# Keeping the second layer norm's rows in SBUF for the routing scatter, with a new block-1 buffer layout and a split prefix sum

A Trainium2 kernel in raw Bass, reviewed for correctness before it was run.

## The reference

~~~python
import numpy as np
import jax
import jax.numpy as jnp
def _softmax(x, axis=-1):
    return jax.nn.softmax(x, axis=axis)
def _gelu(x):
    return jax.nn.gelu(x, approximate=True)
def _silu(x):
    return jax.nn.silu(x)
def _sigmoid(x):
    return jax.nn.sigmoid(x)
def _layernorm(x, axis=-1, eps=1e-05):
    m = jnp.mean(x, axis=axis, keepdims=True)
    v = jnp.var(x, axis=axis, keepdims=True)
    return (x - m) / jnp.sqrt(v + eps)
def _scatter_add(tgt, idx, src, axis=0):
    return tgt.at[idx].add(src)
def _segment_sum(src, seg, n):
    return jax.ops.segment_sum(src, seg, n)
kernel_name = 'mk_flamingo_gated_d1_seqx_r4_4b00b1'
def setup_inputs(seed: int=0):
    np.random.seed(seed)
    _w = jnp.asarray
    def _rec_inputs():
        import jax
        import jax.numpy as jnp
        _rk = jax.random.key(seed)
        x = -0.0002928 + 1 * jax.random.normal(jax.random.fold_in(_rk, 1), (8, 256, 512), jnp.float32)
        _lenS = 256 - jax.random.randint(jax.random.fold_in(_rk, 7), (8,), 0, max(1, 256 // 4) + 1, jnp.int32)
        _lenS2 = 256 - jax.random.randint(jax.random.fold_in(_rk, 8), (8,), 0, max(1, 256 // 4) + 1, jnp.int32)
        fside_S2_0 = -0.00337071 + 1.01897 * jax.random.normal(jax.random.fold_in(_rk, 11), (256,), jnp.float32)
        _ctx_2048P = jax.random.normal(jax.random.fold_in(_rk, 12), (8, 16, 512), jnp.float32)
        _ctx_2048c = jax.random.dirichlet(jax.random.fold_in(_rk, 512), 0.3 * jnp.ones((16,), jnp.float32), (8, 256))
        _ctx_2048t = jnp.einsum('bsk,bkd->bsd', _ctx_2048c, _ctx_2048P)
        _ctx_2048t = _ctx_2048t * jax.lax.rsqrt(jnp.mean(jnp.square(_ctx_2048t)) + 1e-12) * 0.953939
        ctx_2048 = 0.000675642 + 1.00031 * (_ctx_2048t + 0.3 * jax.random.normal(jax.random.fold_in(_rk, 612), (8, 256, 512), jnp.float32))
        _g = jax.random.normal(jax.random.fold_in(_rk, 9001), (2, 1), jnp.float32)
        _g = jnp.sign(_g) * jnp.maximum(jnp.abs(_g), 1.0) + (_g == 0) * 1.0
        g_xattn = _g[0]
        g_ffn = _g[1]
        return (x, fside_S2_0, ctx_2048, g_xattn, g_ffn)
    x, fside_S2_0, ctx_2048, g_xattn, g_ffn = _rec_inputs()
    def _L0_xattn_setup():
        import jax, jax.numpy as jnp
        import numpy as np
        key = jax.random.key(seed)
        ks = jax.random.split(key, 5)
        B, D, L, NH = (2, 256, 512, 8)
        H = D // NH
        return {'v': jax.random.normal(ks[0], (B, D, L), jnp.float32), 'k': jax.random.normal(ks[1], (H, L), jnp.float32) * 0.1, 'bias': jax.random.normal(ks[2], (D,), jnp.float32), 'x1': jax.random.normal(ks[3], (B, D, L), jnp.float32), 'x2': jax.random.normal(ks[4], (B, D, L), jnp.float32), 'num_heads': NH}
    _L0_xattn_all = _L0_xattn_setup()
    _L0_xattn_in = {k: v for k, v in _L0_xattn_all.items() if k in ('k',)}
    del _L0_xattn_all
    def _L0_ffn_setup():
        import jax, jax.numpy as jnp
        import numpy as np
        SEQ, BS, H, I, E = (512, 4, 512, 1024, 8)
        key = jax.random.key(seed)
        ks = jax.random.split(key, 5)
        s = 0.02
        return {'hidden_states': jax.random.normal(ks[0], (SEQ, BS, H), dtype=jnp.float32), 'router_w': jax.random.normal(ks[1], (H, E), dtype=jnp.float32) * s, 'gate_w': jax.random.normal(ks[2], (E, H, I), dtype=jnp.float32) * s, 'up_w': jax.random.normal(ks[3], (E, H, I), dtype=jnp.float32) * s, 'down_w': jax.random.normal(ks[4], (E, I, H), dtype=jnp.float32) * s}
    _L0_ffn_all = _L0_ffn_setup()
    _L0_ffn_in = {k: v for k, v in _L0_ffn_all.items() if k in ('router_w', 'gate_w', 'up_w', 'down_w')}
    del _L0_ffn_all
    return {'x': x, 'fside_S2_0': fside_S2_0, 'ctx_2048': ctx_2048, 'g_xattn': g_xattn, 'g_ffn': g_ffn, 'L0_xattn_k': _L0_xattn_in['k'], 'L0_ffn_router_w': _L0_ffn_in['router_w'], 'L0_ffn_gate_w': _L0_ffn_in['gate_w'], 'L0_ffn_up_w': _L0_ffn_in['up_w'], 'L0_ffn_down_w': _L0_ffn_in['down_w']}
def reference(x, fside_S2_0, ctx_2048, g_xattn, g_ffn, L0_xattn_k, L0_ffn_router_w, L0_ffn_gate_w, L0_ffn_up_w, L0_ffn_down_w):
    import jax
    import jax.numpy as jnp
    def _L0_xattn_ref(v, k, bias, x1, x2, num_heads):
        import jax, jax.numpy as jnp
        import numpy as np
        B, D, L = v.shape
        H = D // num_heads
        fft_size = 2 * L
        vr = v.reshape(B, H, num_heads, L)
        x1r = x1.reshape(B, H, num_heads, L)
        x2r = x2.reshape(B, H, num_heads, L)
        kv = vr[:, :, :, None, :] * x2r[:, :, None, :, :]
        k_f = jnp.fft.rfft(k.astype(jnp.float32), n=fft_size)
        y = jnp.fft.irfft(jnp.fft.rfft(kv, n=fft_size) * k_f[None, :, None, None, :], n=fft_size)[..., :L]
        skip = bias.astype(jnp.float32).reshape(H, num_heads)[None, :, :, None, None]
        y = y + kv * skip
        out = jnp.einsum('bhijl,bhil->bhjl', y, x1r)
        return out.reshape(B, D, L)
    def _L0_ffn_ref(hidden_states, router_w, gate_w, up_w, down_w):
        import jax, jax.numpy as jnp
        import numpy as np
        SEQ, BS, H, I, E = (512, 4, 512, 1024, 8)
        router_logits = jnp.einsum('sbh,he->sbe', hidden_states, router_w)
        routing_indices = jnp.argmax(router_logits, axis=-1)
        routing_weights = jax.nn.sigmoid(jnp.max(router_logits, axis=-1))
        out = jnp.zeros_like(hidden_states)
        for e in range(E):
            mask = (routing_indices == e)[..., None]
            g = jnp.einsum('sbh,hi->sbi', hidden_states, gate_w[e])
            u = jnp.einsum('sbh,hi->sbi', hidden_states, up_w[e])
            y = jnp.einsum('sbi,ih->sbh', jax.nn.silu(g) * u, down_w[e])
            out = out + jnp.where(mask, y, jnp.zeros((), out.dtype))
        return out
    x = x + jnp.tanh(g_xattn[0]) * _L0_xattn_ref(_layernorm(x, axis=-1), L0_xattn_k, fside_S2_0, ctx_2048, ctx_2048, 8)
    x = x + jnp.tanh(g_ffn[0]) * _L0_ffn_ref(_layernorm(x, axis=-1), L0_ffn_router_w, L0_ffn_gate_w, L0_ffn_up_w, L0_ffn_down_w)
    return x
_drawn_inputs = setup_inputs
def setup_inputs(seed=0):
    import zlib
    import numpy as np
    out = dict(_drawn_inputs(seed))
    spreads = {}
    factors = {'L0_ffn_router_w': 4.076,
     'L0_ffn_gate_w': 3.901,
     'L0_ffn_up_w': 3.817,
     'L0_ffn_down_w': 3.818}
    for name, (base, spread) in spreads.items():
        noise = np.random.default_rng([zlib.crc32(name.encode()), seed]).standard_normal(out[name].shape)
        drawn = base * np.exp(spread * noise) if base else spread * noise
        out[name] = jnp.asarray(drawn.astype(out[name].dtype))
    for name, factor in factors.items():
        out[name] = (out[name] * factor).astype(out[name].dtype)
    return out
~~~

## The kernel before

This version passed the check below.

Parts that the change does not touch are left out, as marked.

~~~python
import concourse.bass as bass
from concourse import mybir
from contextlib import ExitStack
def flamingo_layer_kernel(
    nc: bass.Bass,
    x_rows: bass.AP,
    ctx_cols: bass.AP,
    skip: bass.AP,
    g_xattn: bass.AP,
    g_ffn: bass.AP,
    k: bass.AP,
    router_w: bass.AP,
    gate_w: bass.AP,
    up_w: bass.AP,
    down_w: bass.AP,
    out: bass.AP,
):
    f32 = mybir.dt.float32
    f32r = mybir.dt.float32r
    i32 = mybir.dt.int32
    ALU = mybir.AluOpType
    ACT = mybir.ActivationFunctionType
    AX = mybir.AxisListType.X
    P = 128
    G, _, L = x_rows.shape
    H = k.shape[0]
    J = 8
    NB = P // (2 * J)
    LB = L // P
    COL = NB * J * J
    E, _, I = gate_w.shape
    IB = I // P
    TILES = G + E - 1
    EPS = 1e-5
    assert 2 * (G - 2) >= TILES + 2
    NOBODY = 2 * G * P
    KPAD = P + L
    CH = 4
    CW = LB * I // CH
    MW = CH * CW
    kpad = nc.dram_tensor("kpad", [H, KPAD], f32)
    strips = nc.dram_tensor("strips", [H, P, L], f32)
    x2_dram = nc.dram_tensor("x2_dram", [G, P, L], f32)
    xn2_dram = nc.dram_tensor("xn2_dram", [G, P, L], f32)
    sorted_x = nc.dram_tensor("sorted_x", [2 * (G - 2) * P, L + 1], f32)
    base = (nc.sbuf_base + 31) // 32 * 32
    place = [base]
    def put(name, shape, dt=f32, at=None):
        size = 4
        for n in shape[1:]:
            size *= n
        size = (size + 31) // 32 * 32
        if at is None:
            at = place
        t = nc.alloc_sbuf_tensor_at(name, shape, dt, offset=at[0])
        at[0] += size
        return t
    ident = put("ident", [P, P])
    ones = put("ones", [P, P])
# ... lines 60 to 74 left out
    stats = put("stats", [P, 6])
    mv1 = put("mv1", [P, 2])
    ve1 = put("ve1", [P, 1])
    sd1 = put("sd1", [P, 1])
    rs1 = put("rs1", [P, 1])
    mv2 = put("mv2", [P, 2])
    ve2 = put("ve2", [P, 1])
    sd2 = put("sd2", [P, 1])
    rs2 = put("rs2", [P, 1])
    raw = put("raw", [P, CH, CW])
    gate_at = place[0]
    gate = put("gate", [P, 4 * MW], f32r)
    place[0] += 4 * G
    up_at = place[0]
    up = put("up", [P, 4 * MW], f32r)
    down_at = place[0]
    down_hi = put("down_hi", [P, MW], f32r)
    down_lo = put("down_lo", [P, MW], f32r)
    xs = put("xs", [P, L + 1])
    xT_raw = put("xT_raw", [P, LB * P])
    xT_hi = put("xT_hi", [P, LB, P], f32r)
    xT_lo = put("xT_lo", [P, LB, P], f32r)
    hid = put("hid", [P, I])
    mid = put("mid", [P, I])
    hT_hi = put("hT_hi", [P, IB, P], f32r)
    hT_lo = put("hT_lo", [P, IB, P], f32r)
    ys = put("ys", [P, L])
    x2s = put("x2s", [P, L])
    id_next = put("id_next", [P, 1])
    id_held = put("id_held", [P, 1])
    id_rows = put("id_rows", [P, 1], i32)
    att = [gate_at]
    kv = put("kv", [P, 2, LB * COL], f32, att)
    kv_hi = put("kv_hi", [P, 2, 2, LB * COL], f32r, att)
    kv_lo = put("kv_lo", [P, 2, 2, LB * COL], f32r, att)
    prod = put("prod", [P, 2, J + 1, LB * P], f32, att)
    t_raw = put("t_raw", [P, 2, L], f32, att)
    t_hi = put("t_hi", [P, 2, 2, L], f32r, att)
    t_lo = put("t_lo", [P, 2, 2, L], f32r, att)
    x_in = put("x_in", [P, 2, L], f32, att)
    x_res = put("x_res", [P, 2, L], f32, att)
    xn = put("xn", [P, L], f32, att)
    xn2 = put("xn2", [P, L], f32, att)
    xn2T = put("xn2T", [P, LB, P], f32, att)
    vT = put("vT", [P, 2, LB * P], f32, att)
    cT = put("cT", [P, 2, LB * P], f32, att)
    cK = put("cK", [P, 2, LB * P], f32, att)
    vc = put("vc", [P, LB * P], f32, att)
    skip_b = put("skip_b", [P, G * 2 * J], f32, att)
    skip_w = put("skip_w", [P, LB * NB, 2], f32, att)
    router = put("router", [P, LB, E], f32, att)
    fill = put("fill", [P, L + 1], f32, att)
    rt = [up_at + 2 * MW * 4]
    xn_all = put("xn_all", [P, G, L + 1], f32, [gate_at + 2 * MW * 4])
    best = put("best", [P, G], f32, rt)
    hot = put("hot", [P, G, E], f32, rt)
    cand = put("cand", [P, G, E], f32, rt)
    pick = put("pick", [P, G], f32, rt)
    scan_a = put("scan_a", [P, G, E], f32, rt)
    scan_b = put("scan_b", [P, G, E], f32, rt)
    total = put("total", [P, G, E], f32, rt)
    over = put("over", [P, E, G], f32, rt)
    n_tiles = put("n_tiles", [P, E], f32, rt)
    ends = [put(f"ends{n}", [P, E], f32, rt) for n in range(4)]
    used = put("used", [P, E], f32, rt)
    ranks = [put(f"ranks{n}", [P, E], f32, rt) for n in range(4)]
    base_e = put("base_e", [P, E], f32, rt)
    pos_f = put("pos_f", [P, G], f32, rt)
    match = put("match", [P, E, E], f32, rt)
    match2 = put("match2", [P, E, E], f32, rt)
    sel_e = put("sel_e", [P, E], f32, rt)
    sel_end = put("sel_end", [P, E], f32, rt)
    last_q = put("last_q", [P, E], f32, rt)
    past = put("past", [P, TILES, E], f32, rt)
    tq_f = put("tq_f", [P, TILES], f32, rt)
    ctx = ExitStack()
    with ctx:
        def sem(name):
            return ctx.enter_context(nc.semaphore(name))
        psum = [ctx.enter_context(nc.psum_tensor(f"bank{n}", [P, 512], f32)) for n in range(4)]
        pairs = [ctx.enter_context(nc.psum_tensor(f"pair{n}", [P, 1024], f32)) for n in range(2)]
# ... lines 156 to 159 left out
        log_bank = pairs[1][:, 512:512 + E]
        s_const = sem("s_const")
        s_kzero = sem("s_kzero")
        s_kcopy = sem("s_kcopy")
        s_strip = [sem(f"s_strip{n}") for n in range(4)]
        s_zfill = sem("s_zfill")
        s_small = sem("s_small")
        s_tanh = sem("s_tanh")
        s_x = [sem(f"s_x{n}") for n in range(2)]
        s_c = [sem(f"s_c{n}") for n in range(2)]
        s_cK = [sem(f"s_cK{n}") for n in range(2)]
        s_r = [sem(f"s_r{n}") for n in range(2)]
        s_t = sem("s_t")
        s_x2st = [sem(f"s_x2st{n}") for n in range(2)]
        s_xnst = sem("s_xnst")
        s_wraw = [sem(f"s_wraw{n}") for n in range(CH)]
        s_whi = sem("s_whi")
        s_var1 = sem("s_var1")
        s_sd1 = sem("s_sd1")
        s_xn = sem("s_xn")
        s_vtr = sem("s_vtr")
        s_vT = sem("s_vT")
        s_thi = sem("s_thi")
        s_tlo = sem("s_tlo")
# ... lines 184 to 196 left out
        s_sd2 = sem("s_sd2")
        s_xn2 = sem("s_xn2")
        s_x2tr = sem("s_x2tr")
        s_xn2T = sem("s_xn2T")
# ... lines 201 to 204 left out
        def wait(eng, s, value):
            if isinstance(value, int) and value <= 0:
                return
            eng.wait_ge(s, value)
        def stages(eng, body):
# ... lines 210 to 215 left out
            body(G - 1, 1, G // 2 - 1)
        def blk(g, size=1):
            if isinstance(g, int):
                return slice(g * size, (g + 1) * size)
# ... lines 220 to 231 left out
        GATE, UP, DOWN = range(3)
        def load_matrix(eng, kind, e, before=None, q_before=0):
            for c in range(CH):
                if before is not None:
                    eng.wait_ge(s_ready[before], q_before * CH + (c + 1))
                eng.dma_start(raw_chunk(kind, c), weight_chunk(kind, e, c)).then_inc(s_wraw[c], 16)
        def slot_parts(kind, slot, c):
# ... lines 239 to 241 left out
            o = slot * 2 * MW + c * CW
            return w[:, o:o + CW], w[:, o + MW:o + MW + CW]
        with nc.Block() as block:
            @block.sync
            def _(eng):
                def rows(dram, g):
                    return dram[blk(g), :, :].rearrange("o p n -> (o p) n")
                def load_x(g, u, n):
                    wait(eng, s_xn, g - 1)
                    eng.dma_start(x_in[:, u, :], rows(x_rows, g)).then_inc(s_x[u], 16)
                def load_cK(g, u):
                    wait(eng, s_kv, 2 * (g - 1))
                    wait(eng, s_skip, g - 1)
                    eng.dma_start(cK[:, u, :], rows(ctx_cols, g)).then_inc(s_cK[u], 16)
                def load_cT(g, u):
                    wait(eng, s_p, (g - 1) * 2 * LB)
                    wait(eng, s_skp, g - 1)
                    eng.dma_start(cT[:, u, :], rows(ctx_cols, g)).then_inc(s_c[u], 16)
                def strip_of(g):
                    return bass.AP(kpad, 2 * g * KPAD + P, [[KPAD, 2], [-1, P], [1, L]])
                STRIP_PARTS = [range(1), range(1, 2), range(2, G // 2), range(G // 2, G)]
                def make_strips(part):
                    for a in STRIP_PARTS[part]:
                        eng.dma_start(strips[2 * a:2 * a + 2, :, :], strip_of(a)).then_inc(s_strip[part], 16)
                def load_t(g):
                    wait(eng, s_thi, g)
                    wait(eng, s_tlo, g)
                    part = 3 if not isinstance(g, int) or g >= G // 2 else min(g, 2)
                    eng.wait_ge(s_strip[part], 16 * len(STRIP_PARTS[part]))
                    eng.dma_start(t_raw[:, :, :], strips[blk(g, 2), :, :].rearrange("h p n -> p h n"))\
                       .then_inc(s_t, 16)
                def store_x2(g, u):
                    eng.wait_ge(s_x2, g + 1)
                    eng.dma_start(rows(x2_dram, g), x_res[:, u, :]).then_inc(s_x2st[u], 16)
                def store_xn2(g):
                    eng.wait_ge(s_xn2, g + 1)
                    eng.dma_start(rows(xn2_dram, g), xn2[:, :]).then_inc(s_xnst, 16)
                def stage(g, u, n):
                    if known(g, lambda g: g < G - 2):
                        load_x(g + 2, u, n)
                    if known(g, lambda g: g < G - 1):
                        load_cK(g + 1, 1 - u)
                    load_cT(g, u)
                    if known(g, lambda g: g < G - 1):
                        load_t(g + 1)
                    if known(g, lambda g: g >= 2):
                        store_x2(g - 2, u)
                        store_xn2(g - 2)
                        eng.wait_ge(s_x2st[u], 16 * n)
                    eng.dma_start(x_res[:, u, :], rows(x_rows, g)).then_inc(s_r[u], 16)
                    if isinstance(g, int) and g < 2:
                        make_strips(2 + g)
                    if known(g, lambda g: g >= 2):
                        eng.dma_start(sorted_x[blk(g - 2, 2 * P), :].rearrange("(k p) n -> p k n", p=P),
                                      fill[:, :].unsqueeze(1).broadcast_to([P, 2, L + 1])).then_inc(s_zfill, 16)
                eng.dma_start(kpad[:, P:KPAD], k).then_inc(s_kcopy, 16)
                load_x(0, 0, 0)
                eng.wait_ge(s_const, 1)
                eng.dma_start(kpad[:, 0:P], fill[0:H, 0:P]).then_inc(s_kzero, 16)
                load_x(1, 1, 0)
# ... lines 302 to 304 left out
                make_strips(0)
                load_t(0)
                eng.dma_start(tanh_x[:, :], bass.AP(g_xattn.tensor, 0, [[0, P], [1, 1]])).then_inc(s_small, 16)
                eng.dma_start(tanh_f[:, :], bass.AP(g_ffn.tensor, 0, [[0, P], [1, 1]])).then_inc(s_small, 16)
                eng.dma_start(skip_b[:, :], bass.AP(skip.tensor, 0, [[0, P], [1, G * 2 * J]])).then_inc(s_small, 16)
                eng.dma_start(router[:, :, :], router_w.rearrange("(b p) e -> p b e", p=P)).then_inc(s_small, 16)
                make_strips(1)
                eng.wait_ge(s_const, 2)
                stages(eng, stage)
                load_matrix(eng, GATE, 0)
                for g in (G - 2, G - 1):
                    store_x2(g, g % 2)
                    store_xn2(g)
                for u in range(2):
                    eng.wait_ge(s_x2st[u], 16 * (G // 2))
                eng.wait_ge(s_xnst, 16 * G)
                eng.wait_ge(s_zfill, 16 * (G - 2))
            @block.gpsimd
            def _(eng):
                nc.gpsimd.memset(fill[:, 0:L], 0.0).then_inc(s_const, 1)
                nc.gpsimd.memset(fill[:, L:L + 1], float(NOBODY)).then_inc(s_const, 1)
                nc.gpsimd.memset(ident[:, :], 0.0).then_inc(s_const, 1)
                nc.gpsimd.memset(ones[:, :], 1.0).then_inc(s_const, 1)
                eng.wait_ge(s_const, 4)
                nc.gpsimd.affine_select(out=ident[:, :], in_=ident[:, :], compare_op=ALU.not_equal, fill=1.0,
                                        base=0, pattern=[[-1, P]], channel_multiplier=1).then_inc(s_const, 1)
                nc.gpsimd.affine_select(out=upper[:, :], in_=ones[:, :], compare_op=ALU.is_gt, fill=0.0,
                                        base=0, pattern=[[1, P]], channel_multiplier=-1).then_inc(s_const, 1)
                for t, base0, step in ((e_minus, 1 - E, 1), (iota_e, 0, 1), (bounds, 0, P), (iota_t, 0, 1)):
                    nc.gpsimd.iota(t[:, :], pattern=[[step, t.shape[1]]], base=base0, channel_multiplier=0,
                                   allow_small_or_imprecise_dtypes=True).then_inc(s_const, 1)
                def outer(g, u, n, hh):
                    h = 2 * g + hh
                    if hh == 0:
                        eng.wait_ge(s_vT, g + 1)
                        eng.wait_ge(s_cK[u], 16 * (n + 1))
                    wait(eng, s_khi, h - 1)
                    wait(eng, s_klo, h - 1)
                    v = vT[:, u, :].rearrange("p (a r) -> p a r", r=2 * J)[:, :, hh * J:(hh + 1) * J]
                    c = cK[:, u, :].rearrange("p (a r) -> p a r", r=2 * J)[:, :, hh * J:(hh + 1) * J]
                    nc.gpsimd.tensor_tensor(
                        kv[:, hh, :].rearrange("p (a i j) -> p a i j", i=J, j=J),
                        v.unsqueeze(3).broadcast_to([P, LB * NB, J, J]),
                        c.unsqueeze(2).broadcast_to([P, LB * NB, J, J]), ALU.mult).then_inc(s_kv, 1)
                def skip_first(g, u):
                    a = LB * NB
                    wait(eng, s_skw, g)
                    wait(eng, s_skip, g)
                    s_g = skip_b[:, blk(g, 2 * J)]
                    nc.gpsimd.tensor_tensor(
                        vc[:, :].rearrange("p (a r) -> p a r", r=2 * J),
                        vT[:, u, :].rearrange("p (a r) -> p a r", r=2 * J),
                        s_g.unsqueeze(1).broadcast_to([P, a, 2 * J]), ALU.mult).then_inc(s_skv, 1)
                    eng.wait_ge(s_skv, g + 1)
                    nc.gpsimd.tensor_tensor(vc[:, :], vc[:, :], cK[:, u, :], ALU.mult).then_inc(s_skip, 1)
                def skip_last(g, u, n):
                    eng.wait_ge(s_skw, g + 1)
                    eng.wait_ge(s_c[u], 16 * (n + 1))
                    wait(eng, s_att, g - 1)
                    nc.gpsimd.tensor_tensor(
                        prod[:, u, J, :].rearrange("p (a h j) -> p a h j", h=2, j=J),
                        cT[:, u, :].rearrange("p (a h j) -> p a h j", h=2, j=J),
# ... lines 367 to 390 left out
            def _(act):
# ... lines 392 to 394 left out
                def strip_hi(g, u):
                    act.wait_ge(s_t, 16 * (g + 1))
                    wait(act, s_y, (g - 1) * 2 * LB)
                    nc.scalar.activation(t_hi[:, u, :, :], t_raw[:, :, :], ACT.Copy).then_inc(s_thi, 1)
                def v_out(g, u):
                    act.wait_ge(s_vtr, g + 1)
                    wait(act, s_kv, 2 * (g - 1))
                    wait(act, s_skip, g - 1)
                    nc.scalar.activation(vT[:, u, :], v_bank, ACT.Copy).then_inc(s_vT, 1)
                def kv_high(g, u, hh):
                    h = 2 * g + hh
                    act.wait_ge(s_kv, h + 1)
                    wait(act, s_y, (h - 3) * LB)
                    nc.scalar.activation(kv_hi[:, u, hh, :], kv[:, hh, :], ACT.Copy).then_inc(s_khi, 1)
                def logits_out(g):
                    act.wait_ge(s_log, g + 1)
                    nc.scalar.activation(logits[:, blk(g), :].rearrange("p o e -> p (o e)"), log_bank, ACT.Copy)\
                        .then_inc(s_logc, 1)
                def root2(g):
                    act.wait_ge(s_var2, g + 1)
                    nc.scalar.activation(sd2[:, :], ve2[:, :], ACT.Sqrt).then_inc(s_sd2, 1)
                def xn2T_out(g):
                    act.wait_ge(s_x2tr, g + 1)
                    wait(act, s_log, g)
                    nc.scalar.activation(xn2T[:, :, :].rearrange("p b t -> p (b t)"), x2T_bank, ACT.Copy)\
                        .then_inc(s_xn2T, 1)
                def stage(g, u, n):
                    more = known(g, lambda g: g < G - 1)
                    before = known(g, lambda g: g >= 1)
                    if known(g, lambda g: g < G - 2):
                        root1(g + 2)
                    if more:
                        kv_high(g + 1, 1 - u, 0)
                    if known(g, lambda g: g >= 2):
                        logits_out(g - 2)
                    if before:
                        root2(g - 1)
                    if more:
                        strip_hi(g + 1, 1 - u)
                        kv_high(g + 1, 1 - u, 1)
                    if known(g, lambda g: g < G - 2):
                        v_out(g + 2, u)
                    if before:
                        xn2T_out(g - 1)
                root1(0)
                v_out(0, 0)
                root1(1)
                v_out(1, 1)
                strip_hi(0, 0)
                kv_high(0, 0, 0)
                act.wait_ge(s_small, 64)
                nc.scalar.activation(tanh_x[:, :], tanh_x[:, :], ACT.Tanh).then_inc(s_tanh, 1)
                nc.scalar.activation(tanh_f[:, :], tanh_f[:, :], ACT.Tanh).then_inc(s_tanh, 1)
                kv_high(0, 0, 1)
                stages(act, stage)
                logits_out(G - 2)
                root2(G - 1)
                xn2T_out(G - 1)
                logits_out(G - 1)
            @block.vector
            def _(dve):
                def norm_first(src, mv, ve, done, steps, g):
                    nc.vector.bn_stats(stats[:, :], src).then_inc(steps, 1)
                    dve.wait_ge(steps, 3 * g + 1)
                    nc.vector.tensor_copy(mark_dve[:, :], stats[:, 0:1])
                    nc.vector.bn_aggr(mv[:, :], stats[:, :]).then_inc(steps, 1)
                    dve.wait_ge(steps, 3 * g + 2)
                    nc.vector.tensor_scalar(ve[:, :], mv[:, 1:2], EPS, None, ALU.add).then_inc(done, 1)
                def norm_last(dst, src, mv, sd, rs, s_sd, done, steps, g):
                    dve.wait_ge(s_sd, g + 1)
                    nc.vector.reciprocal(rs[:, :], sd[:, :]).then_inc(steps, 1)
                    dve.wait_ge(steps, 3 * g + 3)
                    nc.vector.tensor_scalar(dst, src, mv[:, 0:1], rs[:, 0:1], ALU.subtract, ALU.mult)\
                        .then_inc(done, 1)
# ... lines 469 to 478 left out
                def kv_low(g, u, hh):
                    h = 2 * g + hh
                    dve.wait_ge(s_khi, h + 1)
                    wait(dve, s_y, (h - 3) * LB)
                    nc.vector.tensor_tensor(kv_lo[:, u, hh, :], kv[:, hh, :], kv_hi[:, u, hh, :].bitcast(f32),
                                            ALU.subtract).then_inc(s_klo, 1)
                def product(g, u, n, hh, lb):
# ... lines 486 to 496 left out
                def residual(g, u, n):
                    dve.wait_ge(s_att, g + 1)
                    dve.wait_ge(s_r[u], 16 * (n + 1))
                    nc.vector.scalar_tensor_tensor(out=x_res[:, u, :], in0=att_bank, scalar=tanh_x[:, 0:1],
                                                   in1=x_res[:, u, :], op0=ALU.mult, op1=ALU.add)\
                        .then_inc(s_x2, 1)
                def ln2_first(g, u):
                    dve.wait_ge(s_x2, g + 1)
                    norm_first(x_res[:, u, :], mv2, ve2, s_var2, s_ln2, g)
                def ln2_last(g, u):
                    wait(dve, s_x2tr, g)
                    wait(dve, s_xnst, 16 * g)
                    norm_last(xn2[:, :], x_res[:, u, :], mv2, sd2, rs2, s_sd2, s_xn2, s_ln2, g)
                def skip_sum(g):
                    dve.wait_ge(s_skip, g + 1)
                    wait(dve, s_skp, g)
                    nc.vector.tensor_reduce(skip_w[:, :, :],
                                            vc[:, :].rearrange("p (a h i) -> p a h i", h=2, i=J), AX, ALU.add)\
                        .then_inc(s_skw, 1)
                def stage(g, u, n):
                    more = known(g, lambda g: g < G - 1)
# ... lines 518 to 552 left out
            def _(pe):
# ... lines 554 to 585 left out
                def sum_heads(g, u):
# ... lines 587 to 590 left out
                    for lb in range(LB):
                        for i in terms:
                            last = nc.tensor.matmul(att_bank[:, lb * P:(lb + 1) * P],
                                                    prod[:, u, i, lb * P:(lb + 1) * P], ident[:, :],
                                                    start=(i == 0), stop=(i == J), is_transpose=True)
                    last.then_inc(s_att, 1)
                def x2_in(g):
                    pe.wait_ge(s_xn2, g + 1)
                    wait(pe, s_xn2T, g)
                    transposes(x2T_bank, xn2, s_x2tr)
                def stage(g, u, n):
                    before = known(g, lambda g: g >= 1)
# ... lines 603 to 613 left out
                    conv(g, u, 1, (3,))
                pe.wait_ge(s_const, 6)
                v_in(0)
                v_in(1)
                stages(pe, stage)
                logits_of(G - 2)
                sum_heads(G - 1, 1)
                x2_in(G - 1)
                logits_of(G - 1)
        s_xall = [sem(f"s_xall{n}") for n in range(4)]
        s_hot = sem("s_hot")
        s_cnt = sem("s_cnt")
        s_pos = sem("s_pos")
        s_tab = sem("s_tab")
        s_num = sem("s_num")
        s_sorted = sem("s_sorted")
        s_scat = [sem(f"s_scat{n}") for n in range(G)]
        s_rt = sem("s_rt")
        def routing_loads(eng):
            for n in range(4):
                q = G // 4
                eng.dma_start(xn_all[:, n * q:(n + 1) * q, 0:L],
                              xn2_dram[n * q:(n + 1) * q, :, :].rearrange("g p n -> p g n")).then_inc(s_xall[n], 16)
            load_matrix(eng, UP, 0, GATE, 0)
            load_matrix(eng, DOWN, 0, UP, 0)
        def routing_high_parts(act):
            for kind in (GATE, UP):
                for c in range(CH):
                    act.wait_ge(s_wraw[c], 16 * (kind + 1))
                    nc.scalar.activation(slot_parts(kind, 0, c)[0], raw[:, c, :], ACT.Copy).then_inc(s_whi, 1)
        def routing_counts(pe):
            pe.wait_ge(s_hot, 1)
            flat = hot[:, :, :].rearrange("p g e -> p (g e)")
            nc.tensor.matmul(psum[0][:, 0:G * E], upper[:, :], flat, start=True, stop=True)
            nc.tensor.matmul(psum[1][:, 0:G * E], ones[:, :], flat, start=True, stop=True).then_inc(s_cnt, 1)
        def routing(dve):
            done = [0]
# ... lines 651 to 654 left out
            V = nc.vector
# ... lines 656 to 666 left out
            src, dst = total, scan_a
            shift = 1
            while shift < G:
                V.tensor_copy(dst[:, 0:shift, :], src[:, 0:shift, :])
                step(V.tensor_tensor(dst[:, shift:G, :], src[:, shift:G, :], src[:, 0:G - shift, :], ALU.add))
                src, dst = dst, (scan_b if dst is scan_a else scan_a)
                shift *= 2
            counts = src[:, G - 1, :]
            step(V.tensor_tensor(over[:, :, :], counts.unsqueeze(2).broadcast_to([P, E, G]),
                                 bounds[:, :].unsqueeze(1).broadcast_to([P, E, G]), ALU.is_gt))
            step(V.tensor_reduce(n_tiles[:, :], over[:, :, :], AX, ALU.add))
            step(V.tensor_scalar(n_tiles[:, 0:1], n_tiles[:, 0:1], 1.0, None, ALU.max))
            step(V.tensor_scalar(used[:, :], n_tiles[:, :], 0.0, None, ALU.is_gt))
            step(V.tensor_copy(ends[0][:, :], n_tiles[:, :]))
            step(V.tensor_copy(ranks[0][:, :], used[:, :]))
            for n, shift in enumerate((1, 2, 4)):
                for s in (ends, ranks):
                    V.tensor_copy(s[n + 1][:, 0:shift], s[n][:, 0:shift])
                    step(V.tensor_tensor(s[n + 1][:, shift:E], s[n][:, shift:E], s[n][:, 0:E - shift], ALU.add))
            end_e, rank_e = ends[3], ranks[3]
            step(V.tensor_tensor(base_e[:, :], end_e[:, :], n_tiles[:, :], ALU.subtract))
            step(V.tensor_scalar(base_e[:, :], base_e[:, :], float(P), None, ALU.mult))
            step(V.tensor_tensor(dst[:, :, :], src[:, :, :], total[:, :, :], ALU.subtract))
            step(V.tensor_tensor(dst[:, :, :], psum[0][:, 0:G * E].rearrange("p (g e) -> p g e", e=E),
                                 dst[:, :, :], ALU.add))
            step(V.tensor_tensor(dst[:, :, :], dst[:, :, :], base_e[:, :].unsqueeze(1).broadcast_to(ge), ALU.add))
            step(V.tensor_tensor(dst[:, :, :], dst[:, :, :], hot[:, :, :], ALU.mult))
            step(V.tensor_reduce(pos_f[:, :], dst[:, :, :], AX, ALU.add))
            V.tensor_copy(pos[:, :], pos_f[:, :]).then_inc(s_pos, 1)
            ee = [P, E, E]
            step(V.tensor_scalar(last_q[:, :], iota_e[:, :], rank_e[:, E - 1:E], -1.0, ALU.subtract, ALU.is_ge))
            step(V.tensor_scalar(last_q[:, :], last_q[:, :], end_e[:, E - 1:E], None, ALU.mult))
            step(V.tensor_scalar(rank_e[:, :], rank_e[:, :], -1.0, None, ALU.add))
            step(V.tensor_tensor(match[:, :, :], rank_e[:, :].unsqueeze(1).broadcast_to(ee),
                                 iota_e[:, :].unsqueeze(2).broadcast_to(ee), ALU.is_equal))
            step(V.tensor_tensor(match[:, :, :], match[:, :, :], used[:, :].unsqueeze(1).broadcast_to(ee),
                                 ALU.mult))
            step(V.tensor_tensor(match2[:, :, :], match[:, :, :], iota_e[:, :].unsqueeze(1).broadcast_to(ee),
                                 ALU.mult))
            step(V.tensor_reduce(sel_e[:, :], match2[:, :, :], AX, ALU.add))
            step(V.tensor_tensor(match2[:, :, :], match[:, :, :], end_e[:, :].unsqueeze(1).broadcast_to(ee),
                                 ALU.mult))
            step(V.tensor_reduce(sel_end[:, :], match2[:, :, :], AX, ALU.add))
            step(V.tensor_tensor(sel_end[:, :], sel_end[:, :], last_q[:, :], ALU.max))
            te = [P, TILES, E]
            step(V.tensor_tensor(past[:, :, :], iota_t[:, :].unsqueeze(2).broadcast_to(te),
                                 sel_end[:, :].unsqueeze(1).broadcast_to(te), ALU.is_ge))
            step(V.tensor_reduce(tq_f[:, :], past[:, :, :], AX, ALU.add))
            V.tensor_copy(load_e[:, :], sel_e[0:1, :])
            V.tensor_copy(end_q[:, :], sel_end[0:1, :])
            V.tensor_copy(n_used[:, 0:1], end_e[0:1, E - 1:E])
            V.tensor_scalar(n_used[:, 1:2], end_e[0:1, E - 1:E], -1.0, None, ALU.add)
            V.tensor_copy(tile_q[:, :], tq_f[0:1, :]).then_inc(s_tab, 1)
            for kind in (GATE, UP):
                for c in range(CH):
                    hi, lo = slot_parts(kind, 0, c)
                    dve.wait_ge(s_whi, kind * CH + c + 1)
                    V.tensor_tensor(lo, raw[:, c, :], hi.bitcast(f32), ALU.subtract).then_inc(s_ready[kind], 1)
        def routing_scatter(eng):
            nc.gpsimd.iota(xn_all[:, :, L:L + 1], pattern=[[P, G]], base=0, channel_multiplier=1,
                           allow_small_or_imprecise_dtypes=True).then_inc(s_num, 1)
            eng.wait_ge(s_num, 1)
            eng.wait_ge(s_pos, 1)
            for g in range(G):
                if g % (G // 4) == 0:
                    eng.wait_ge(s_xall[g // (G // 4)], 16)
                nc.gpsimd.indirect_dma_start(
                    out=sorted_x[:, :], out_offset=bass.IndirectOffsetOnAxis(ap=pos[:, g:g + 1], axis=0),
                    in_=xn_all[:, g, :], in_offset=None).then_inc(s_scat[g], 16)
            for g in range(G):
                eng.wait_ge(s_scat[g], 16)
            nc.gpsimd.tensor_copy(mark_pool[:, 0:1], ones[:, 0:1]).then_inc(s_sorted, 1)
            eng.wait_ge(s_sorted, 1)
        gate_bank = pairs[0]
        up_bank = pairs[1]
# ... lines 742 to 764 left out
        FIRST = 5
# ... lines 766 to 776 left out
        with nc.Block() as block:
# ... lines 778 to 825 left out
            def _(act):
                def load(t):
                    act.dma_start(xs[:, :], sorted_x[blk(t, P), :]).then_inc(s_xs, 16)
                def x_parts(t):
                    act.wait_ge(s_xtr, t + 1)
                    nc.scalar.activation(flat(xT_hi), x_bank[:, :], ACT.Copy)
                    wait(act, s_xlo, t)
                    nc.scalar.activation(xT_raw[:, :], x_bank[:, :], ACT.Copy).then_inc(s_xT, 1)
                def out_tile(t):
                    act.wait_ge(s_down, t + 1)
                    wait(act, s_out, 16 * t)
                    nc.scalar.activation(ys[:, :], out_bank[:, :], ACT.Copy, scale=tanh_f[:, 0:1]).then_inc(s_ys, 1)
                def tile(t):
                    act.wait_ge(s_gate, t + 1)
                    nc.scalar.activation(hid[:, :], gate_bank[:, :], ACT.Silu).then_inc(s_silu, 1)
                    act.wait_ge(s_up, t + 1)
                    wait(act, s_hlo, t)
                    nc.scalar.activation(mid[:, :], up_bank[:, :], ACT.Copy).then_inc(s_upc, 1)
                    x_parts(t + 1)
                    if known(t, lambda t: t > 0):
# ... lines 846 to 866 left out
            def _(eng):
                one = ones[:, 0:1]
                def after(place, *waits):
                    for s, value in waits:
                        wait(eng, s, value)
                    nc.gpsimd.tensor_tensor(mark_pool[:, place:place + 1], one, one, ALU.mult)
                def low_x(t):
# ... lines 874 to 876 left out
                    wait(eng, s_held, t)
                    nc.gpsimd.tensor_tensor(id_next[:, :], xs[:, L:L + 1], one, ALU.mult).then_inc(s_next, 1)
                def out_rows(t):
                    eng.wait_ge(s_ys, t + 1)
                    eng.wait_ge(s_x2s, 16 * (t + 1))
                    nc.gpsimd.tensor_tensor(ys[:, :], ys[:, :], x2s[:, :], ALU.add).then_inc(s_add, 1)
                    after(0, (s_add, t + 1))
                    nc.gpsimd.indirect_dma_start(
                        out=out.rearrange("g p n -> (g p) n"),
                        out_offset=bass.IndirectOffsetOnAxis(ap=id_rows[:, 0:1], axis=0),
                        in_=ys[:, :], in_offset=None, bounds_check=G * P - 1, oob_is_err=False).then_inc(s_out, 16)
                def tile(t):
                    eng.wait_ge(s_next, t + 1)
                    nc.gpsimd.tensor_tensor(id_held[:, :], id_next[:, :], one, ALU.mult).then_inc(s_held, 1)
                    eng.wait_ge(s_silu, t + 1)
                    eng.wait_ge(s_upc, t + 1)
                    nc.gpsimd.tensor_tensor(hid[:, :], hid[:, :], mid[:, :], ALU.mult).then_inc(s_hid, 1)
                    low_x(t + 1)
                    if known(t, lambda t: t > 0):
# ... lines 896 to 899 left out
                    after(1, (s_held, t + 1), (s_out, 16 * t))
                    nc.gpsimd.tensor_copy(id_rows[:, :], id_held[:, :]).then_inc(s_ids, 1)
                    after(2, (s_ids, t + 1))
                    nc.gpsimd.indirect_dma_start(
# ... lines 904 to 906 left out
                routing_scatter(eng)
                nc.gpsimd.memset(x2s[:, :], 0.0).then_inc(s_clean, 1)
                eng.wait_ge(s_clean, 1)
                low_x(0)
# ... lines 911 to 914 left out
            def _(pe):
# ... lines 916 to 945 left out
                def tile(t):
# ... lines 947 to 949 left out
                    wait(pe, s_silu, t)
                    pe.wait_ge(s_ready[GATE], (q + 1) * CH)
                    project(gate_bank, gate, slot, s_gate)
                    wait(pe, s_upc, t)
# ... lines 954 to 968 left out
_NAMES = {
# ... lines 970 to 973 left out
def kernel(**inputs):
# ... lines 975 to 989 left out
    for name, a in arrays.items():
        arrays[name] = a = np.ascontiguousarray(a)
        args.append(nc.dram_tensor(name, a.shape, mb.dt.from_np(a.dtype), kind="ExternalInput").ap())
    args.append(nc.dram_tensor("out", arrays["x_rows"].shape, mb.dt.float32, kind="ExternalOutput").ap())
# ... lines 994 to 997 left out
~~~

## The change

The normalised rows of the second layer norm no longer go out to `xn2_dram` and back. The Scalar engine copies each group straight into `xn_all`, which now lives through the first block. To make room, `kv` and `kv_hi` move onto `raw` and gate slot 0, the other attention buffers start at `up_at`, and the first gate load moves into the second block. The routing prefix sums are split, so the positions the scatter needs are ready before the rank table is built.

~~~diff
--- before.py
+++ after.py
@@ -40,9 +40,8 @@
     MW = CH * CW
     kpad = nc.dram_tensor("kpad", [H, KPAD], f32)
     strips = nc.dram_tensor("strips", [H, P, L], f32)
     x2_dram = nc.dram_tensor("x2_dram", [G, P, L], f32)
-    xn2_dram = nc.dram_tensor("xn2_dram", [G, P, L], f32)
     sorted_x = nc.dram_tensor("sorted_x", [2 * (G - 2) * P, L + 1], f32)
     base = (nc.sbuf_base + 31) // 32 * 32
     place = [base]
     def put(name, shape, dt=f32, at=None):
@@ -80,8 +79,9 @@
     mv2 = put("mv2", [P, 2])
     ve2 = put("ve2", [P, 1])
     sd2 = put("sd2", [P, 1])
     rs2 = put("rs2", [P, 1])
+    raw_at = place[0]
     raw = put("raw", [P, CH, CW])
     gate_at = place[0]
     gate = put("gate", [P, 4 * MW], f32r)
     place[0] += 4 * G
@@ -102,11 +102,14 @@
     x2s = put("x2s", [P, L])
     id_next = put("id_next", [P, 1])
     id_held = put("id_held", [P, 1])
     id_rows = put("id_rows", [P, 1], i32)
-    att = [gate_at]
-    kv = put("kv", [P, 2, LB * COL], f32, att)
-    kv_hi = put("kv_hi", [P, 2, 2, LB * COL], f32r, att)
+    xn_all = put("xn_all", [P, G, L + 1], f32, [gate_at + 2 * MW * 4])
+    low = [raw_at]
+    kv = put("kv", [P, 2, LB * COL], f32, low)
+    kv_hi = put("kv_hi", [P, 2, 2, LB * COL], f32r, low)
+    assert low[0] <= gate_at + 2 * MW * 4
+    att = [up_at]
     kv_lo = put("kv_lo", [P, 2, 2, LB * COL], f32r, att)
     prod = put("prod", [P, 2, J + 1, LB * P], f32, att)
     t_raw = put("t_raw", [P, 2, L], f32, att)
     t_hi = put("t_hi", [P, 2, 2, L], f32r, att)
@@ -124,9 +127,8 @@
     skip_w = put("skip_w", [P, LB * NB, 2], f32, att)
     router = put("router", [P, LB, E], f32, att)
     fill = put("fill", [P, L + 1], f32, att)
     rt = [up_at + 2 * MW * 4]
-    xn_all = put("xn_all", [P, G, L + 1], f32, [gate_at + 2 * MW * 4])
     best = put("best", [P, G], f32, rt)
     hot = put("hot", [P, G, E], f32, rt)
     cand = put("cand", [P, G, E], f32, rt)
     pick = put("pick", [P, G], f32, rt)
@@ -134,11 +136,11 @@
     scan_b = put("scan_b", [P, G, E], f32, rt)
     total = put("total", [P, G, E], f32, rt)
     over = put("over", [P, E, G], f32, rt)
     n_tiles = put("n_tiles", [P, E], f32, rt)
-    ends = [put(f"ends{n}", [P, E], f32, rt) for n in range(4)]
+    ends = [put(f"ends{n}", [P, E], f32, rt) for n in range(3)]
     used = put("used", [P, E], f32, rt)
-    ranks = [put(f"ranks{n}", [P, E], f32, rt) for n in range(4)]
+    ranks = [put(f"ranks{n}", [P, E], f32, rt) for n in range(3)]
     base_e = put("base_e", [P, E], f32, rt)
     pos_f = put("pos_f", [P, G], f32, rt)
     match = put("match", [P, E, E], f32, rt)
     match2 = put("match2", [P, E, E], f32, rt)
@@ -170,9 +172,9 @@
         s_cK = [sem(f"s_cK{n}") for n in range(2)]
         s_r = [sem(f"s_r{n}") for n in range(2)]
         s_t = sem("s_t")
         s_x2st = [sem(f"s_x2st{n}") for n in range(2)]
-        s_xnst = sem("s_xnst")
+        s_xnc = sem("s_xnc")
         s_wraw = [sem(f"s_wraw{n}") for n in range(CH)]
         s_whi = sem("s_whi")
         s_var1 = sem("s_var1")
         s_sd1 = sem("s_sd1")
@@ -272,11 +274,8 @@
                        .then_inc(s_t, 16)
                 def store_x2(g, u):
                     eng.wait_ge(s_x2, g + 1)
                     eng.dma_start(rows(x2_dram, g), x_res[:, u, :]).then_inc(s_x2st[u], 16)
-                def store_xn2(g):
-                    eng.wait_ge(s_xn2, g + 1)
-                    eng.dma_start(rows(xn2_dram, g), xn2[:, :]).then_inc(s_xnst, 16)
                 def stage(g, u, n):
                     if known(g, lambda g: g < G - 2):
                         load_x(g + 2, u, n)
                     if known(g, lambda g: g < G - 1):
@@ -285,9 +284,8 @@
                     if known(g, lambda g: g < G - 1):
                         load_t(g + 1)
                     if known(g, lambda g: g >= 2):
                         store_x2(g - 2, u)
-                        store_xn2(g - 2)
                         eng.wait_ge(s_x2st[u], 16 * n)
                     eng.dma_start(x_res[:, u, :], rows(x_rows, g)).then_inc(s_r[u], 16)
                     if isinstance(g, int) and g < 2:
                         make_strips(2 + g)
@@ -310,15 +308,12 @@
                 eng.dma_start(router[:, :, :], router_w.rearrange("(b p) e -> p b e", p=P)).then_inc(s_small, 16)
                 make_strips(1)
                 eng.wait_ge(s_const, 2)
                 stages(eng, stage)
-                load_matrix(eng, GATE, 0)
                 for g in (G - 2, G - 1):
                     store_x2(g, g % 2)
-                    store_xn2(g)
                 for u in range(2):
                     eng.wait_ge(s_x2st[u], 16 * (G // 2))
-                eng.wait_ge(s_xnst, 16 * G)
                 eng.wait_ge(s_zfill, 16 * (G - 2))
             @block.gpsimd
             def _(eng):
                 nc.gpsimd.memset(fill[:, 0:L], 0.0).then_inc(s_const, 1)
@@ -332,8 +327,10 @@
                                         base=0, pattern=[[1, P]], channel_multiplier=-1).then_inc(s_const, 1)
                 for t, base0, step in ((e_minus, 1 - E, 1), (iota_e, 0, 1), (bounds, 0, P), (iota_t, 0, 1)):
                     nc.gpsimd.iota(t[:, :], pattern=[[step, t.shape[1]]], base=base0, channel_multiplier=0,
                                    allow_small_or_imprecise_dtypes=True).then_inc(s_const, 1)
+                nc.gpsimd.iota(xn_all[:, :, L:L + 1], pattern=[[P, G]], base=0, channel_multiplier=1,
+                               allow_small_or_imprecise_dtypes=True).then_inc(s_const, 1)
                 def outer(g, u, n, hh):
                     h = 2 * g + hh
                     if hh == 0:
                         eng.wait_ge(s_vT, g + 1)
@@ -417,8 +414,12 @@
                     act.wait_ge(s_x2tr, g + 1)
                     wait(act, s_log, g)
                     nc.scalar.activation(xn2T[:, :, :].rearrange("p b t -> p (b t)"), x2T_bank, ACT.Copy)\
                         .then_inc(s_xn2T, 1)
+                def xn2_out(g):
+                    act.wait_ge(s_xn2, g + 1)
+                    nc.scalar.activation(xn_all[:, blk(g), 0:L].rearrange("p o n -> p (o n)"), xn2[:, :], ACT.Copy)\
+                        .then_inc(s_xnc, 1)
                 def stage(g, u, n):
                     more = known(g, lambda g: g < G - 1)
                     before = known(g, lambda g: g >= 1)
                     if known(g, lambda g: g < G - 2):
@@ -434,8 +435,9 @@
                         kv_high(g + 1, 1 - u, 1)
                     if known(g, lambda g: g < G - 2):
                         v_out(g + 2, u)
                     if before:
+                        xn2_out(g - 1)
                         xn2T_out(g - 1)
                 root1(0)
                 v_out(0, 0)
                 root1(1)
@@ -450,8 +452,9 @@
                 logits_out(G - 2)
                 root2(G - 1)
                 xn2T_out(G - 1)
                 logits_out(G - 1)
+                xn2_out(G - 1)
             @block.vector
             def _(dve):
                 def norm_first(src, mv, ve, done, steps, g):
                     nc.vector.bn_stats(stats[:, :], src).then_inc(steps, 1)
@@ -504,9 +507,9 @@
                     dve.wait_ge(s_x2, g + 1)
                     norm_first(x_res[:, u, :], mv2, ve2, s_var2, s_ln2, g)
                 def ln2_last(g, u):
                     wait(dve, s_x2tr, g)
-                    wait(dve, s_xnst, 16 * g)
+                    wait(dve, s_xnc, g)
                     norm_last(xn2[:, :], x_res[:, u, :], mv2, sd2, rs2, s_sd2, s_xn2, s_ln2, g)
                 def skip_sum(g):
                     dve.wait_ge(s_skip, g + 1)
                     wait(dve, s_skp, g)
@@ -619,22 +622,17 @@
                 logits_of(G - 2)
                 sum_heads(G - 1, 1)
                 x2_in(G - 1)
                 logits_of(G - 1)
-        s_xall = [sem(f"s_xall{n}") for n in range(4)]
         s_hot = sem("s_hot")
         s_cnt = sem("s_cnt")
         s_pos = sem("s_pos")
         s_tab = sem("s_tab")
-        s_num = sem("s_num")
         s_sorted = sem("s_sorted")
         s_scat = [sem(f"s_scat{n}") for n in range(G)]
         s_rt = sem("s_rt")
         def routing_loads(eng):
-            for n in range(4):
-                q = G // 4
-                eng.dma_start(xn_all[:, n * q:(n + 1) * q, 0:L],
-                              xn2_dram[n * q:(n + 1) * q, :, :].rearrange("g p n -> p g n")).then_inc(s_xall[n], 16)
+            load_matrix(eng, GATE, 0)
             load_matrix(eng, UP, 0, GATE, 0)
             load_matrix(eng, DOWN, 0, UP, 0)
         def routing_high_parts(act):
             for kind in (GATE, UP):
@@ -675,16 +673,15 @@
             step(V.tensor_tensor(over[:, :, :], counts.unsqueeze(2).broadcast_to([P, E, G]),
                                  bounds[:, :].unsqueeze(1).broadcast_to([P, E, G]), ALU.is_gt))
             step(V.tensor_reduce(n_tiles[:, :], over[:, :, :], AX, ALU.add))
             step(V.tensor_scalar(n_tiles[:, 0:1], n_tiles[:, 0:1], 1.0, None, ALU.max))
-            step(V.tensor_scalar(used[:, :], n_tiles[:, :], 0.0, None, ALU.is_gt))
-            step(V.tensor_copy(ends[0][:, :], n_tiles[:, :]))
-            step(V.tensor_copy(ranks[0][:, :], used[:, :]))
-            for n, shift in enumerate((1, 2, 4)):
-                for s in (ends, ranks):
-                    V.tensor_copy(s[n + 1][:, 0:shift], s[n][:, 0:shift])
-                    step(V.tensor_tensor(s[n + 1][:, shift:E], s[n][:, shift:E], s[n][:, 0:E - shift], ALU.add))
-            end_e, rank_e = ends[3], ranks[3]
+            def sums(steps):
+                for n, shift in enumerate((1, 2, 4)):
+                    V.tensor_copy(steps[n + 1][:, 0:shift], steps[n][:, 0:shift])
+                    step(V.tensor_tensor(steps[n + 1][:, shift:E], steps[n][:, shift:E],
+                                         steps[n][:, 0:E - shift], ALU.add))
+                return steps[3]
+            end_e = sums([n_tiles, *ends])
             step(V.tensor_tensor(base_e[:, :], end_e[:, :], n_tiles[:, :], ALU.subtract))
             step(V.tensor_scalar(base_e[:, :], base_e[:, :], float(P), None, ALU.mult))
             step(V.tensor_tensor(dst[:, :, :], src[:, :, :], total[:, :, :], ALU.subtract))
             step(V.tensor_tensor(dst[:, :, :], psum[0][:, 0:G * E].rearrange("p (g e) -> p g e", e=E),
@@ -692,8 +689,10 @@
             step(V.tensor_tensor(dst[:, :, :], dst[:, :, :], base_e[:, :].unsqueeze(1).broadcast_to(ge), ALU.add))
             step(V.tensor_tensor(dst[:, :, :], dst[:, :, :], hot[:, :, :], ALU.mult))
             step(V.tensor_reduce(pos_f[:, :], dst[:, :, :], AX, ALU.add))
             V.tensor_copy(pos[:, :], pos_f[:, :]).then_inc(s_pos, 1)
+            step(V.tensor_scalar(used[:, :], n_tiles[:, :], 0.0, None, ALU.is_gt))
+            rank_e = sums([used, *ranks])
             ee = [P, E, E]
             step(V.tensor_scalar(last_q[:, :], iota_e[:, :], rank_e[:, E - 1:E], -1.0, ALU.subtract, ALU.is_ge))
             step(V.tensor_scalar(last_q[:, :], last_q[:, :], end_e[:, E - 1:E], None, ALU.mult))
             step(V.tensor_scalar(rank_e[:, :], rank_e[:, :], -1.0, None, ALU.add))
@@ -722,15 +721,10 @@
                     hi, lo = slot_parts(kind, 0, c)
                     dve.wait_ge(s_whi, kind * CH + c + 1)
                     V.tensor_tensor(lo, raw[:, c, :], hi.bitcast(f32), ALU.subtract).then_inc(s_ready[kind], 1)
         def routing_scatter(eng):
-            nc.gpsimd.iota(xn_all[:, :, L:L + 1], pattern=[[P, G]], base=0, channel_multiplier=1,
-                           allow_small_or_imprecise_dtypes=True).then_inc(s_num, 1)
-            eng.wait_ge(s_num, 1)
             eng.wait_ge(s_pos, 1)
             for g in range(G):
-                if g % (G // 4) == 0:
-                    eng.wait_ge(s_xall[g // (G // 4)], 16)
                 nc.gpsimd.indirect_dma_start(
                     out=sorted_x[:, :], out_offset=bass.IndirectOffsetOnAxis(ap=pos[:, g:g + 1], axis=0),
                     in_=xn_all[:, g, :], in_offset=None).then_inc(s_scat[g], 16)
             for g in range(G):
~~~

## The check

The check is the build for the chip, then a run in the instruction-level simulator with its race detector on. The run must end, and the outputs must be finite and agree with the reference within bounds. The ways it can end:

A. it passes
B. a data race: two accesses to the same memory (SBUF, PSUM or DRAM) that nothing orders, a PSUM bank conflict among them
C. a semaphore race: a wait that different increments can meet, or an increment or clear that is not ordered with a wait and can change what the wait sees
D. deadlock or hang: instructions wait on each other for ever, whether the build finds the cycle, the simulator stops, or the run times out
E. NaN or inf turns up in an output or on the way
F. wrong values: finite, but they differ from the reference by more than the check allows
G. a read of memory that was never written or still holds another tile's data, or an access out of bounds
H. the build refuses the kernel: no space, an operand or instruction that the hardware rules do not allow, or a check of the builder such as low-precision accumulation
I. the chip stops the program with an error

## The review, before the run

Sizes: G=16, L=512, LB=4, MW=4096, E=8.

**Layout.** `kv` takes 16384 bytes, exactly `raw`. `kv_hi` takes 32768 and ends at `gate_at + 2 * MW * 4`, so the assert holds with equality. `xn_all` is 16·513·4 = 32832 bytes. It ends at `gate_at` + 65600, which is `up_at` because of `place[0] += 4 * G`, so `kv_lo` does not touch it. The attention buffers end about 122272 bytes past `up_at`, inside `hT_lo`. Safe.

**Across the blocks.** `load_matrix(eng, GATE, 0)` had to leave block 1, since `raw` is now `kv`, and it did. The old version already wrote `xn_all` over `kv_hi`/`kv_lo` from GpSimd in block 2, after the PE reads in block 1, and the block boundary orders engines. That also covers the last `xn2_out` and the early iota before the scatter.

**`xn_all` in block 1.** The iota writes column L and ACT writes columns 0 to L-1, so the bytes are disjoint. The extra `s_const` increment comes after every awaited value shown (1, 2, 4, 6).

**`xn2` reuse.** DVE waits for `s_x2tr` and `s_xnc` at g before overwriting, and ACT counts once per group. `xn2_out(g - 1)` sits before `xn2T_out(g - 1)`, whose wait already implies `s_xn2`, so no cycle appears. The tail supplies group 15.

**Prefix sums.** `[n_tiles, *ends]` has four entries and `steps[3]` is the inclusive sum. `n_tiles` and `used` survive. The copy followed by a stepped add matches the existing scan.

**Rearrange.** `xn_all[:, blk(g), 0:L].rearrange("p o n -> p (o n)")` merges a size-1 dimension whose step is 513 rather than 512. This should be legal for one element; it is a small build risk.

**`x_res`, the least trusted place.** It has two slots. In stage g, sync refills slot u with `eng.dma_start(x_res[:, u, :], rows(x_rows, g))`. The slot's last readers for group g-2 are DVE's `bn_stats` in `ln2_first` and the final `tensor_scalar` in `ln2_last`, which takes `x_res[:, u, :]` as source and increments `s_xn2`.

Before the change, `store_xn2(g - 2)` ran just ahead of the refill. Its `eng.wait_ge(s_xn2, g + 1)`, called with g-2, therefore held the refill until `ln2_last(g - 2)` had finished. The removed store carried that buffer-free wait as a side effect.

Now the waits directly before the refill are `s_x2 >= g - 1`, in `store_x2`, and `s_x2st[u] >= 16 * n`. The first says `residual(g - 2)` has written the slot, which happens before either norm read. The second says only that the store DMA has read it.

For middle stages, `load_t(g + 1)` waits on `s_tlo`, which might order the refill by accident, depending on the hidden DVE stage order. The last stage has no such help. At g=15, `load_x`, `load_cK` and `load_t` are all skipped by their `known` guards.

What remains there is `load_cT(15)`, with `s_p >= 112` and `s_skp >= 14`, both about groups up to 13's products. Then come `s_x2 >= 14` and `s_x2st[1] >= 112`. Stage 14's `load_t(15)` gave only `s_tlo >= 15`, strip work for group 14, a stage earlier than `ln2_last(13)`.

ACT's `root2(g - 1)` places `ln2_last(13)` in stage 14, after `residual(13)`. So the DMA writing group 15 into `x_res[:, 1, :]` and DVE reading group 13 from it have no path between them. `s_r` orders only the DMA against the later `residual(15)`.

If the DMA lands first, `xn2` for group 13 would be normalised from the wrong rows. The race detector should report the missing order first. Repair: before the refill, add `eng.wait_ge(s_xn2, g - 1)` for g >= 2.

Chances: A 5%, B 83%, C 1%, D 2%, E 1%, F 2%, G 1%, H 5%, I 0%.

Forecast: B

## The result

The version failed with a data race.

~~~text
RaceCondition: Single-core race (core 0)
WRITE(x_res_102) without proper synchronization with prior op READ(x_res_102) which is DVE instruction #370, but this WRITE is only synchronized with DVE instructions through #363. The current op is SDMA packets on HWDGE queue of SP (qSPDynamicHW) engines 0,1,2,3,4,5,6,7,8,9,10,11,12,13,14,15 (#128 on engine 0).
Prior Instruction I-1156 : DVE TensorScalarPtr wait:S[s_ln2]>=42 out=[dt.float32@xn2_104_set:[[512, 128], [1, 512]]] in=[dt.float32@x_res_102_set+512:[[1024, 128], [1, 512]], dt.float32@mv2_71_set:[[2, 128], [1, 1]], dt.float32@rs2_74_set:[[1, 128], [1, 1]]] op0=AluOpType.subtract reverse0=False op1=AluOpType.mult reverse1=False apply_transpose=False is_tensor_scalar_addr=False is_scalar_tensor_tensor=False is_tensor_tensor_scan=False negate_second_output=False  update:S[s_xn2]++1
Current Instruction I-325 :  SP DMACopy wait:S[s_x2st1]>=112 out=[dt.float32@x_res_102_set+512:[[1024, 128], [1, 512]]] in=[dt.float32@x_rows_set+983040:[[512, 128], [1, 512]]] queue=qSPDynamicHW mode=Copy oob_is_err=True cce_op=AluOpType.bypass single_packet=False ant_dge_precooked=True  update:S[s_r1]+=16
~~~

## The repair

A later version passed the same check. Against the failing version:

~~~diff
--- before.py
+++ after.py
@@ -280,18 +280,19 @@
                         load_x(g + 2, u, n)
                     if known(g, lambda g: g < G - 1):
                         load_cK(g + 1, 1 - u)
                     load_cT(g, u)
                     if known(g, lambda g: g < G - 1):
                         load_t(g + 1)
                     if known(g, lambda g: g >= 2):
                         store_x2(g - 2, u)
                         eng.wait_ge(s_x2st[u], 16 * n)
+                        eng.wait_ge(s_xn2, g - 1)
                     eng.dma_start(x_res[:, u, :], rows(x_rows, g)).then_inc(s_r[u], 16)
                     if isinstance(g, int) and g < 2:
                         make_strips(2 + g)
                     if known(g, lambda g: g >= 2):
                         eng.dma_start(sorted_x[blk(g - 2, 2 * P), :].rearrange("(k p) n -> p k n", p=P),
                                       fill[:, :].unsqueeze(1).broadcast_to([P, 2, L + 1])).then_inc(s_zfill, 16)
                 eng.dma_start(kpad[:, P:KPAD], k).then_inc(s_kcopy, 16)
                 load_x(0, 0, 0)
                 eng.wait_ge(s_const, 1)
~~~

## Why

The fault is a reuse of an `x_res` slot with no wait on its last reader. `x_res` has two slots. In stage g the Sync engine refills slot u with `eng.dma_start(x_res[:, u, :], rows(x_rows, g)).then_inc(s_r[u], 16)`. That slot held group g-2. Its last reader on VectorE is the `tensor_scalar` in `norm_last`, called from `ln2_last`, which writes `xn2` and increments `s_xn2`.

Before the change, `store_xn2(g - 2)` stood ahead of the refill. Its first line, `eng.wait_ge(s_xn2, g + 1)` with g-2 put in, held the Sync engine until the norm of group g-2 had finished. The wait was written for the store, but it also protected `x_res`. The change removed `store_xn2(g - 2)` because `xn2_dram` was gone, and the wait went with it.

The tool's message can be tied to trips by its numbers:
- The read waits for `S[s_ln2]>=42`. `norm_last` waits for `3 * g + 3`, so g is 13.
- Its input is at offset +512, which is slot 1, the slot of an odd group.
- The write's source is `x_rows` at +983040, and 15·128·512 = 983040, so it is the refill for g = 15.
- It waits for `S[s_x2st1]>=112`, which is `16 * n` with n = 7, the last stage.

So the DMA for group 15 may write slot 1 while VectorE still reads group 13 from it.

The waits left before the refill do not cover that read. `s_x2 >= 14` says only that `residual(13)` has written the slot. `s_x2st[1] >= 112` says only that the stores have read it. `load_cT(15)` waits for `s_p >= 112` and `s_skp >= 14`, which concern products. `load_x`, `load_cK` and `load_t` are guarded off in this stage. The detector agrees: the write is ordered after VectorE instructions up to #363, and the read is #370.

The repair adds one line, `eng.wait_ge(s_xn2, g - 1)`, directly before the refill. At g = 15 it waits for 14. `s_xn2` rises once per group, so the 14th increment belongs to group 13's `tensor_scalar`. The earlier `bn_stats` read is covered too, since the `tensor_scalar` itself waits for `s_ln2` to reach 42. This is a cure: it restores the order the old store supplied, with no store. The version with it passed the check.

The repair is that one line, so the rest of the change has no part in this failure. That takes in the moved `kv` and `kv_hi`, `xn_all` in the first block, the early iota, the later gate load and the split prefix sums. The two `store_xn2` calls removed from the tail had no refill after them in that block.

The printed code alone does not settle whether stages 2 to 14 were also unordered. The report names only g = 15. Earlier stages may be ordered through `load_t(g + 1)` and its wait on `s_tlo`, but the VectorE stage order is among the lines left out. Which wait gave the bound #363 is not shown either.

## On a chip

It could do harm on a chip: no wait in the printed code stops the group 15 load from landing in the slot while VectorE still reads group 13, which would give wrong `xn2` rows. The Trainium skill's "Trainium Architecture — The Big Picture" says the engines run in parallel and meet only through semaphores, and calls unsynchronised access to the same memory a real hazard. How often the DMA would win is not shown.

## The review in hindsight

The forecast was right, and it named the buffer, the two groups and the repair line. The deciding step was to look at a removed call for what else it ordered: "The removed store carried that buffer-free wait as a side effect." From there it listed the waits that the last stage still puts in front of the refill with real numbers (`s_p >= 112`, `s_skp >= 14`, `s_x2 >= 14`, `s_x2st[1] >= 112`) and asked of each which instruction it vouches for.

Choosing the last stage also mattered. In the middle stages the hidden VectorE order left open whether `s_tlo` closes the gap. At g = 15 the `known` guards remove `load_t`, and the review judged the `s_tlo >= 15` left from stage 14 to come a stage too early; the tool reported exactly that stage. The merged `rearrange` that it held as a small build risk was no obstacle: the build went through to the race detector. No real flaw stands in the review.

## What to carry to other kernels

When a change removes a DMA or an instruction, list the waits it carried and ask which other buffers they protected. A wait on a store's source may also be the only thing that frees a different buffer for reuse. For each refill of a slot, list every reader, on each engine and in each DMA, and for each one look for a wait before the refill that cannot be met until that reader has finished; a semaphore from the slot's writer or from another reader does not by itself show that. Work the peeled first and last trips separately, because guards can remove waits that order the middle trips.
